# A change to a kernel

A Trainium2 kernel in raw Bass. Each change is traced through the code before it is run; then its result is given, and at the end why.

## The inputs

The reference program's inputs, by name, type and shape:

~~~text
x: float32 [16, 256, 256]
ctx_1024: float32 [16, 256, 256]
L0_attn_Wqkv: float32 [256, 768]
L0_attn_Wproj: float32 [256, 256]
L0_attn_lambda_q1: float32 [128]
L0_attn_lambda_k1: float32 [128]
L0_attn_lambda_q2: float32 [128]
L0_attn_lambda_k2: float32 [128]
L0_xattn_w_q: float32 [256, 256]
L0_xattn_w_k: float32 [256, 256]
L0_xattn_w_v: float32 [256, 256]
L0_xattn_w_o: float32 [256, 256]
L0_xattn_b_o: float32 [256]
L0_ffn_sg_w: float32 [512, 256]
L0_ffn_su_w: float32 [512, 256]
L0_ffn_sd_w: float32 [256, 512]
L0_ffn_router_w: float32 [8, 256]
L0_ffn_routing_bias: float32 [8]
L0_ffn_wg: float32 [8, 512, 256]
L0_ffn_wu: float32 [8, 512, 256]
L0_ffn_wd: float32 [8, 256, 512]
L1_attn_in_proj_w: float32 [1288, 256]
L1_attn_conv_w: float32 [768, 1, 4]
L1_attn_conv_b: float32 [768]
L1_attn_norm_w: float32 [512]
L1_attn_out_proj_w: float32 [256, 512]
L1_attn_dt_bias: float32 [8]
L1_attn_A_log: float32 [8]
L1_attn_D_param: float32 [8]
L1_xattn_Wq: float32 [256, 256]
L1_xattn_bq: float32 [256]
L1_xattn_Wk: float32 [256, 256]
L1_xattn_bk: float32 [256]
L1_xattn_Wv: float32 [256, 256]
L1_xattn_bv: float32 [256]
L1_xattn_Wo: float32 [256, 256]
L1_xattn_bo: float32 [256]
L1_ffn_wi_w: float32 [1024, 256]
L1_ffn_wo_w: float32 [256, 1024]
L1_ffn_lora_As: float32 [8, 16, 256]
L1_ffn_lora_Bs: float32 [8, 1024, 16]
L1_ffn_top_k_indices: int32 [2]
L1_ffn_top_k_values: float32 [2]
~~~

## The kernel

This version passes the check below. Parts that the changes do not touch are left out, as marked.

~~~python
import math
from contextlib import ExitStack
import numpy as np
import concourse.bass as bass
import concourse.mybir as mybir
from concourse.alu_op_type import AluOpType as ALU
ACT = mybir.ActivationFunctionType
AX = mybir.AxisListType
F32 = mybir.dt.float32
F32R = mybir.dt.float32r
BF16 = mybir.dt.bfloat16
I32 = mybir.dt.int32
U32 = mybir.dt.uint32
P = 128
B = 16
S = 256
D = 256
QT = S // P
KT = D // P
HD = 16
EPS = 1e-5
LAMBDA_INIT = 0.8 - 0.6 * math.exp(-0.3)
MASKED = -1e30
class Step:
    def __init__(self, j, c, count=B):
        self.j, self.c, self.count = j, c, count
    def at(self, d=0):
        return self.j * 2 + (self.c + d)
    def nth(self, d=0):
        return self.j + (self.c + d) // 2
    def parity(self, d=0):
        return (self.c + d) % 2
    def has(self, d):
        return not isinstance(self.j, int) or 0 <= self.at(d) < self.count
    def done(self, d=0):
        if isinstance(self.j, int):
            return min(max(self.at(d) + 1, 0), self.count)
        return self.at(d) + 1
def batches(eng, body, first, last, peel_head, peel_tail, count=B):
    lo, hi = first + peel_head, last + 1 - peel_tail
    pairs = (hi - lo) // 2
    for t in range(first, lo):
        body(Step(0, t, count))
    with eng.Fori(0, pairs) as j:
        body(Step(j, lo, count))
        body(Step(j, lo + 1, count))
    for t in range(lo + 2 * pairs, last + 1):
        body(Step(0, t, count))
def product3(pe, out, a, b, start, stop, **kw):
# ... lines 50 to 55 stand in the diff
        self.numbers = []
    def sb(self, name, shape, dt=F32):
        return self.stack.enter_context(self.nc.sbuf_tensor(f"{self.stage}_{name}", shape, dt))
    def ps(self, name, shape=(P, 512), dt=F32):
        return self.stack.enter_context(self.nc.psum_tensor(f"{self.stage}_{name}", list(shape), dt))
    def sem(self, name):
        semaphore = self.stack.enter_context(self.nc.semaphore(f"{self.stage}_{name}"))
        self.numbers.append(semaphore.num)
        return semaphore
    def sems(self, name, n=2):
        return [self.sem(f"{name}{i}") for i in range(n)]
    def block(self):
        self.stack.callback(self.clear_semaphores)
        return self.stack.enter_context(self.nc.Block())
    def clear_semaphores(self):
        with self.nc.Block() as block:
            @block.gpsimd
            def _(pool):
                first = last = None
                for number in sorted(self.numbers):
                    if first is None or number != last + 1:
                        if first is not None:
                            pool.sem_clear(range(first, last + 1))
                        first = number
                    last = number
                pool.sem_clear(range(first, last + 1))
class Lasting:
    def __init__(self, nc, stack, a):
        m = Memory(nc, stack, "lasting")
        self.a = a
        self.ident = m.sb("ident", [P, P])
        self.identb = m.sb("identb", [P, P], BF16)
        self.mask = m.sb("mask", [P, 2, P], BF16)
        self.ones = m.sb("ones", [P, 2, 32])
        self.y_out = [m.sb(f"y_out{i}", [P, QT, D]) for i in range(2)]
        self.stored = {stage: m.sems(f"stored_{stage}_") for stage in ("self", "cross", "moee", "ssm", "causal")}
        self.tables_there = m.sem("tables_there")
    def load_constants(self, sp, loaded):
        sp.dma_start(self.identb[:], self.a["identb"]).then_inc(loaded, 16)
        sp.dma_start(self.mask[:], self.a["mask"]).then_inc(loaded, 16)
        sp.dma_start(self.ones[:], self.a["ones"]).then_inc(loaded, 16)
    def wait_stored(self, eng, stage, count=B):
        for p in range(2):
            eng.wait_ge(self.stored[stage][p], (count + 1 - p) // 2 * 16)
class RowNorm:
    def __init__(self, m, x_in, x_out, y_done, y_out):
        self.m, self.y_done = m, y_done
        self.x_rows = x_in.rearrange("(b q p) d -> b p q d", q=QT, p=P)
        self.o_rows = x_out.rearrange("(b q p) d -> b p q d", q=QT, p=P)
        self.x_res = [m.sb(f"x_res{i}", [P, QT, D]) for i in range(2)]
        self.y_out = y_out
        self.r, self.stats, self.mv = m.sb("r", [P, QT, D]), m.sb("stats", [P, QT, 6]), m.sb("mv", [P, QT, 2])
        self.gate, self.var_eps, self.rstd = m.sb("gate", [P, 1]), m.sb("var_eps", [P, QT]), m.sb("rstd", [P, QT])
        self.neg_half = m.sb("neg_half", [P, QT])
        self.half_set = m.sem("half_set")
        self.res_loaded, self.stored = m.sems("res_loaded"), m.sems("stored")
        self.r_ready, self.stat_ready, self.mean_ready, self.eps_ready = (
            m.sem("r_ready"), m.sem("stat_ready"), m.sem("mean_ready"), m.sem("eps_ready"))
        self.rstd_ready, self.out_ready = m.sem("rstd_ready"), m.sem("out_ready")
    def load(self, sp, st, d):
        p = st.parity(d)
        if st.has(d - 2):
            sp.wait_ge(self.r_ready, st.done(d - 2))
        sp.dma_start(self.x_res[p][:], self.x_rows[st.at(d)]).then_inc(self.res_loaded[p], 16)
    def store(self, sp, st, d):
        sp.wait_ge(self.out_ready, st.done(d))
        sp.dma_start(self.o_rows[st.at(d)], self.y_out[st.parity(d)][:]).then_inc(self.stored[st.parity(d)], 16)
    def all_stored(self, sp):
        for p in range(2):
            sp.wait_ge(self.stored[p], B // 2 * 16)
    def residual(self, dve, st, d, banks, row_scale=None):
        n, p = st.done(d), st.parity(d)
        dve.wait_ge(self.y_done, n)
        dve.wait_ge(self.res_loaded[p], (st.nth(d) + 1) * 16)
        if st.has(d - 1):
            dve.wait_ge(self.out_ready, st.done(d - 1))
        for q in range(QT):
            if row_scale is None:
                last = dve.tensor_tensor(self.r[:, q, :], banks[q], self.x_res[p][:, q, :], ALU.add)
            else:
                last = dve.scalar_tensor_tensor(self.r[:, q, :], banks[q], row_scale[:, q:q + 1],
                                                self.x_res[p][:, q, :], ALU.mult, ALU.add)
        last.then_inc(self.r_ready, 1)
    def moments(self, dve, st, d):
        n = st.done(d)
        dve.wait_ge(self.r_ready, n)
        for q in range(QT):
# ... lines 143 to 171 left out
def cross_attention(nc, stage, x_in, x_out, ctx_t, biases, has_qkv_bias, causal, place_ahead, there, lasting, before,
                    ahead, kept=None):
    H, PAIRS = 16, 8
    TERMS = 3 * HD
    HALF = P // 2
# ... lines 177 to 179 left out
    with ExitStack() as stack:
        m = Memory(nc, stack, stage)
        w_hi = m.sb("w_hi", [P, 4, KT, D], F32R)
        w_lo = m.sb("w_lo", [P, 4, KT, D], F32R)
        ident, identb, mask, ones = lasting.ident, lasting.identb, lasting.mask, lasting.ones
# ... lines 185 to 218 left out
        max_ps = [m.ps(f"max_ps{i}", (P, 2, 512)) for i in range(2)]
# ... lines 220 to 222 left out
        qk_dram = [nc.dram_tensor(f"{stage}_qk{i}", (2, TERMS, H * S), F32, kind="Internal").ap()
# ... lines 224 to 259 left out
        def _(sp):
# ... lines 261 to 267 left out
            def load_stack(st, tile):
# ... lines 269 to 271 left out
                for ab in range(2):
                    h0 = 8 * tile + 4 * ab
                    sp.dma_start(stacks[p][ab * HALF:ab * HALF + TERMS, :, 4 * tile:4 * tile + 4, :].bitcast(F32),
                                 qk_dram[p][:, :, h0 * S:(h0 + 4) * S].rearrange("w r (h s) -> r w h s", s=S)
                                 ).then_inc(stacked[tile][p], 16)
            def save(st, which, hi, both, split, hi_ready, lo_ready, saved):
                rows = qk_dram[st.parity(3)][which].rearrange("(t e) (h c) -> (e h) t c", e=HD, c=2 * S)
                parts = split[:].rearrange("p l k s -> p l (k s)").bitcast(F32)
                sp.wait_ge(hi_ready, st.done(3))
                sp.dma_start(rows[:, hi, :], parts[:, 0, :]).then_inc(saved, 16)
                sp.wait_ge(lo_ready, st.done(3))
                sp.dma_start(rows[:, both:both + 2, :], parts).then_inc(saved, 16)
# ... lines 284 to 310 left out
        def _(pe):
# ... lines 312 to 321 left out
            def project(w, hi, lo, done):
                for f in range(KT):
                    for k in range(KT):
                        cols = slice(f * P, (f + 1) * P)
# ... lines 326 to 329 left out
            def rows_product(w, hi, lo, done):
                for q in range(QT):
                    for k in range(KT):
                        cols = slice(q * P, (q + 1) * P)
# ... lines 334 to 338 left out
                pe.wait_ge(xlo_ready, st.done(3))
                if not st.has(2):
                    pe.wait_ge(w_hi_ready, 1)
                    pe.wait_ge(w_lo_ready, 1)
                project(0, x_hi, x_lo, q_done)
            def project_k(st):
                if st.has(-2):
                    pe.wait_ge(r_ready, st.done(-2))
                elif st.has(1):
                    pe.wait_ge(v_kept, st.done(1))
                elif st.has(2):
                    pe.wait_ge(q_kept, st.done(2))
                pe.wait_ge(chi_ready, st.done(3))
                pe.wait_ge(clo_ready, st.done(3))
                if not st.has(2):
                    pe.wait_ge(k_hi_ready, 1)
                    pe.wait_ge(k_lo_ready, 1)
                project(1, c_hi[st.parity(3)], c_lo[st.parity(3)], k_done)
            def project_v(st):
                if st.has(2):
                    pe.wait_ge(q_kept, st.done(2))
                else:
                    pe.wait_ge(r_ready, st.done(-3))
                rows_product(2, c_hi[st.parity(1)], c_lo[st.parity(1)], v_done)
            def output(st):
                if st.has(1):
                    pe.wait_ge(v_kept, st.done(1))
                elif st.has(-3):
                    pe.wait_ge(r_ready, st.done(-3))
                pe.wait_ge(ohi_ready, 2 * st.done(-2))
                pe.wait_ge(olo_ready, 2 * st.done(-2))
                rows_product(3, o_hi, o_lo, y_done)
            def transpose_max(st, d, tile):
                p = st.parity(d)
                pe.wait_ge(max_kept, st.at(d) * PAIRS + 4 * tile + 4)
                pe.transpose(max_ps[1][0:H, 0, 0:P], neg_max[p][:, tile].rearrange("p a c q -> p (a c q)"),
                             ident[:]).then_inc(maxT_done, 1)
            def max_scores(st, i):
                p, (tile, par, a, col) = st.parity(1), place(i)
                if i % 4 == 0:
                    pe.wait_ge(stacked[tile][p], (st.nth(1) + 1) * 2 * 16)
                n = st.at(1) * PAIRS + i
                if i >= 2 or st.has(0):
                    pe.wait_ge(max_kept, n - 1)
                if i == 1 and st.has(0):
                    pe.wait_ge(maxT_kept, 2 * st.done(0))
                if i == 5:
                    pe.wait_ge(maxT_kept, 2 * st.at(1) + 1)
                for q in range(QT):
                    keys = P if causal and q == 0 else S
                    for ab in range(2):
                        at = slice(ab * HALF, ab * HALF + TERMS)
                        last = pe.matmul(max_ps[i % 2][:, ab, q * S:q * S + keys],
# ... lines 392 to 401 stand in the diff
                if i % 4 == 0:
                    pe.wait_ge(row_loaded[tile][p], (st.nth(0) + 1) * 32)
                n = st.at(0) * PAIRS + i
                if i >= 1 or st.has(-1):
                    pe.wait_ge(prob_ready, n)
                for j, k in enumerate((1, 0)):
                    first_q = P if causal and k == 1 else 0
                    for ab in range(2):
                        at = slice(ab * HALF, ab * HALF + TERMS + 1)
                        last = pe.matmul(score_ps[:, ab, j * S + first_q:(j + 1) * S],
                                         k_stack[p][at, col, k * P:(k + 1) * P], q_stack[p][at, col, first_q:],
                                         start=True, stop=True, skip_group_check=causal)
                last.then_inc(score_done, 1)
            def weighted(st, d, g):
                p, tile, par = st.parity(d), g // 2, g % 2
                pe.wait_ge(prob_masked if causal else prob_ready, st.at(d) * PAIRS + 2 * g + 2)
                if g == 0:
                    pe.wait_ge(v_padded, 2 * st.done(d))
                if par == 0 and (tile or st.has(d - 1)):
                    pe.wait_ge(comb_ready, st.at(d) * 2 + tile)
                for part in range(4):
                    k = part % 2
                    first_q = P if causal and k == 1 else 0
                    cols = slice((1 - k) * S + first_q, (2 - k) * S)
                    for quad in range(4):
                        rows = slice(32 * quad, 32 * quad + 32)
                        if part < 2:
                            lhs = v_pad[p][:, k, tile * 4 + quad, par, :, :].rearrange("p a e -> p (a e)")
                            out0 = 0
                        else:
                            lhs, out0 = ones[:, par, :], S
                        last = pe.matmul(out_ps[rows, out0 + first_q:out0 + S], lhs,
                                         probs[g][:, quad % 2, quad // 2, cols],
                                         start=(par == 0 and part == 0),
                                         stop=(par == 1 and part == 3), skip_group_check=True)
                last.then_inc(pv_done, 1)
            def body(st):
                for i in range(PAIRS):
                    if st.has(0):
                        scores(st, i)
                    if st.has(1):
                        max_scores(st, i)
                    if i == 0 and st.has(0):
                        transpose_max(st, 0, 1)
                    if i == 4 and st.has(1):
                        transpose_max(st, 1, 0)
                    if i == 5 and st.has(3):
                        transpose_x(st)
                    if i == 1 and st.has(-1):
                        weighted(st, -1, 3)
                    if i in (3, 5, 7) and st.has(0):
                        weighted(st, 0, i // 2 - 1)
                    if i == 0 and st.has(1):
# ... lines 455 to 464 left out
        def _(act):
# ... lines 466 to 486 left out
            def keep_max(st, d, tile):
# ... lines 488 to 490 left out
                nc.scalar.activation(max_row[:, tile, :], max_ps[1][0:H, 0, 0:P], ACT.Identity
                                     ).then_inc(maxT_kept, 1)
            def load_row(st, d, tile):
                p = st.parity(d)
                act.wait_ge(maxT_kept, st.at(d) * 2 + tile + 1)
                for ab in range(2):
                    at = ab * HALF + TERMS
                    row = q_stack[p][at:at + 1, tile * 4:(tile + 1) * 4, :].bitcast(F32)
                    act.dma_start(row.rearrange("o c (q t) -> o (c q) t", q=QT),
                                  max_row[ab * 8:(ab + 1) * 8, tile, :].bitcast(F32)
# ... lines 501 to 565 left out
        def _(dve):
# ... lines 567 to 579 left out
            def take_max(st, i):
# ... lines 581 to 584 left out
                bank = max_ps[i % 2]
                if causal:
                    dve.tensor_reduce(neg_max[p][:, tile, :, col % 4, 0:1], bank[:, :, 0:P], AX.X, ALU.max, negate=True)
                    last = dve.tensor_reduce(neg_max[p][:, tile, :, col % 4, 1:2], bank[:, :, S:2 * S], AX.X, ALU.max,
                                             negate=True)
                else:
                    last = dve.tensor_reduce(neg_max[p][:, tile, :, col % 4, :],
                                             bank[:].rearrange("p a (q k) -> p a q k", q=QT),
# ... lines 593 to 643 left out
        def _(pool):
# ... lines 645 to 665 left out
            def mask_probs(st, i):
                pool.wait_ge(prob_ready, st.at(0) * PAIRS + i + 1)
                diagonal = probs[i // 2][:, i % 2, :, P:3 * P].rearrange("p a (j t) -> p a j t", t=P)
                pool.sem_inc(inputs_there, 1)
                pool.affine_select(diagonal, diagonal, [[0, 2], [0, 2], [1, P]], ALU.is_ge, zero, base=0,
# ... lines 671 to 722 left out
def self_attention(nc, stage, x_in, x_out, weights, w_out, lambdas, coef_parts, lambda_init, lasting, aside, ahead):
    H, PAIRS, TILES, JQ, JK, GROUPS = 32, 16, 4, 32, 8, 8
    TERMS = 3 * HD
    HALF = P // 2
# ... lines 727 to 730 left out
    with ExitStack() as stack:
        m = Memory(nc, stack, stage)
# ... lines 733 to 743 left out
        ident, identb, mask, ones = lasting.ident, lasting.identb, lasting.mask, lasting.ones
# ... lines 745 to 781 left out
        max_ps = [m.ps(f"max_ps{i}", (P, 2, 512)) for i in range(2)]
# ... lines 783 to 818 left out
        def rows_of(ab, n):
            return slice(ab * HALF, ab * HALF + n)
# ... lines 821 to 825 left out
        def _(sp):
# ... lines 827 to 844 left out
            def load_queries(st, ab):
                p = st.parity(2)
                if st.has(1):
                    sp.wait_ge(max_done, st.at(1) * PAIRS + 2 + 2 * ab)
                sp.dma_start(q_raw[p][rows_of(ab, TERMS)].rearrange("r j t -> r (j t)").bitcast(F32),
                             q_dram[p][ab]).then_inc(landed[p], 16)
            sp.wait_ge(zeroed, FILLS)
            def body(st):
# ... lines 853 to 859 left out
                if st.has(2):
                    sp.wait_ge(saved, st.done(2) * SAVES)
                    for ab in range(2):
                        sp.dma_start(k_raw[p2][rows_of(ab, TERMS)].rearrange("r j t -> r (j t)").bitcast(F32),
                                     k_dram[p2][ab]).then_inc(landed[p2], 16)
# ... lines 865 to 885 left out
        def _(pe):
# ... lines 887 to 902 left out
            def features(f0, n, done):
                for f in range(n):
                    for k in range(KT):
                        cols = slice((f0 + f) * P, (f0 + f + 1) * P)
# ... lines 907 to 909 left out
            def rows_product(width, a_hi, a_lo, tiles, rhs, done):
                for q in range(QT):
                    for k in range(tiles):
                        cols = slice(q * P, (q + 1) * P)
# ... lines 914 to 916 left out
            def project_q(st, part):
                if part == 0:
                    if st.has(-1):
                        pe.wait_ge(r_ready, st.done(-1))
                    pe.wait_ge(xhi_ready, st.done(3))
                    pe.wait_ge(xlo_ready, st.done(3))
                else:
                    pe.wait_ge(q_kept, 2 * st.done(3) - 1)
                features(2 * part, 2, q_done)
            def project_k(st):
                pe.wait_ge(q_kept, 2 * st.done(3))
                features(4, 1, k_done)
            def project_v(st):
                pe.wait_ge(k_kept, st.done(3))
                rows_product(P, x_hi, x_lo, KT,
                             lambda k: (w_hi[:, k, 2 * D + P:], w_lo[:, k, 2 * D + P:]), v_done)
            def output_1(st):
                if not st.has(-1):
                    pe.wait_ge(w_lo_ready, 2)
                if st.has(3):
                    pe.wait_ge(v_kept, st.done(3))
                elif st.has(-1):
                    pe.wait_ge(r_ready, st.done(-1))
                pe.wait_ge(ohi_ready, TILES * st.done(0))
                pe.wait_ge(olo_ready, TILES * st.done(0))
                rows_product(D, o_hi, o_lo, TILES, lambda k: (wo_hi[:, k, :], wo_lo[:, k, :]), y1_done)
            def output_2(st):
                if st.has(3):
                    pe.wait_ge(xlo_ready, st.done(3))
                pe.wait_ge(yhi_ready, st.done(-1))
                pe.wait_ge(ylo_ready, st.done(-1))
                rows_product(D, y_hi, y_lo, QT,
                             lambda k: (wo_hi[:, TILES + k, :], wo_lo[:, TILES + k, :]), y_done)
            def transpose_max(st, d, tile):
                pe.wait_ge(max_kept, st.at(d) * PAIRS + 4 * tile + 4)
                pe.transpose(max_ps[1][0:2 * GROUPS, 0, 0:P], neg_max[:, tile].rearrange("p a c q -> p (a c q)"),
                             ident[:]).then_inc(maxT_done, 1)
            def max_scores(st, i):
                p, (tile, par, a, c) = st.parity(1), place(i)
                if i == 0:
                    pe.wait_ge(k_sorted, st.done(1))
                if i % 4 == 0:
                    pe.wait_ge(q_sorted[tile], st.done(1))
                n = st.at(1) * PAIRS + i
                if i >= 2 or st.has(0):
                    pe.wait_ge(max_kept, n - 1)
                if i % 4 == 1 and (i > 1 or st.has(0)):
                    pe.wait_ge(maxT_kept, st.at(1) * TILES + tile)
                for q in range(QT):
                    for ab in range(2):
                        rows = rows_of(ab, TERMS)
                        last = pe.matmul(max_ps[i % 2][:, ab, q * S:q * S + (q + 1) * P],
# ... lines 969 to 978 stand in the diff
                if i % 4 == 0:
                    pe.wait_ge(row_loaded[tile][p], (st.nth(d) + 1) * 16)
                if i >= 1 or st.has(d - 1):
                    pe.wait_ge(prob_ready, st.at(d) * PAIRS + i)
                for j, k in enumerate((1, 0)):
                    for ab in range(2):
                        rows = rows_of(ab, TERMS + 1)
                        last = pe.matmul(score_ps[:, ab, j * S + k * P:(j + 1) * S],
                                         k_stack[p][rows, tile, k * P:(k + 1) * P], q_stack[rows, 4 * tile + c, k * P:],
                                         start=True, stop=True, skip_group_check=True)
                last.then_inc(score_done, 1)
            def weighted(st, d, g):
                p, tile, par = st.parity(d), g // 2, g % 2
                pe.wait_ge(prob_masked, st.at(d) * PAIRS + 2 * g + 2)
                if g == 0:
                    pe.wait_ge(v_padded, 2 * st.done(d))
                if par == 0 and (tile or st.has(d - 1)):
                    pe.wait_ge(comb_ready, st.at(d) * TILES + tile)
                for part in range(4):
                    k = part % 2
                    first_q = P if k == 1 else 0
                    cols = slice((1 - k) * S + first_q, (2 - k) * S)
                    for quad in range(4):
                        rows = slice(32 * quad, 32 * quad + 32)
                        if part < 2:
                            lhs = v_pad[p][:, 2 * (4 * (quad // 2) + tile) + k, par, :, :].rearrange("p a e -> p (a e)")
                            out0 = 0
                        else:
                            lhs, out0 = ones[:, par, :], S
                        last = pe.matmul(out_ps[rows, out0 + first_q:out0 + S], lhs,
                                         probs[g % 4][:, quad % 2, quad // 2, cols],
                                         start=(par == 0 and part == 0),
                                         stop=(par == 1 and part == 3), skip_group_check=True)
                last.then_inc(pv_done, 1)
            def body(st):
                for i in range(PAIRS):
                    d, pair = now(st, i)
                    if st.has(d):
                        scores(st, d, pair)
                    if st.has(1):
                        max_scores(st, i)
                    if i == 0 and st.has(0):
                        transpose_max(st, 0, 3)
                    if i in (4, 8, 12) and st.has(1):
                        transpose_max(st, 1, i // 4 - 1)
                    if i in (1, 3, 5, 7, 9) and st.has(0):
                        weighted(st, 0, i // 2 + 3)
                    if i in (11, 13, 15) and st.has(1):
                        weighted(st, 1, i // 2 - 5)
                    if st.has(3):
                        if i == 0:
                            transpose_x(st)
# ... lines 1031 to 1042 left out
        def _(act):
            act.wait_ge(lam_step, 2)
            nc.scalar.activation(lam_exp[:], lam_sum[:], ACT.Exp).then_inc(lam_exp_ready, 1)
            def keep_max(st, d, tile):
# ... lines 1047 to 1049 left out
                nc.scalar.activation(max_row[:, tile, :], max_ps[1][0:2 * GROUPS, 0, 0:P], ACT.Identity
                                     ).then_inc(maxT_kept, 1)
            def load_row(st, d, tile):
                p = st.parity(d)
                act.wait_ge(maxT_kept, st.at(d) * TILES + tile + 1)
                rows = q_stack[TERMS:HALF + TERMS + 1:HALF, 4 * tile:4 * tile + 4, :].bitcast(F32)
                act.dma_start(rows.rearrange("a c (q t) -> a (c q) t", q=QT),
# ... lines 1057 to 1160 left out
        def _(dve):
# ... lines 1162 to 1192 left out
            def take_max(st, i):
# ... lines 1194 to 1197 left out
                bank = max_ps[i % 2]
                dve.tensor_reduce(neg_max[:, tile, :, c, 0:1], bank[:, :, 0:P], AX.X, ALU.max, negate=True)
                dve.tensor_reduce(neg_max[:, tile, :, c, 1:2], bank[:, :, S:2 * S], AX.X, ALU.max,
# ... lines 1201 to 1252 left out
        def _(pool):
# ... lines 1254 to 1262 left out
            def mask_probs(st, d, i):
                pool.wait_ge(prob_ready, st.at(d) * PAIRS + i + 1)
                diagonal = probs[i // 2 % 4][:, i % 2, :, P:3 * P].rearrange("p a (j t) -> p a j t", t=P)
                pool.sem_inc(inputs_there, 1)
                pool.affine_select(diagonal, diagonal, [[0, 2], [0, 2], [1, P]], ALU.is_ge, zero, base=0,
# ... lines 1268 to 1303 left out
            def split_q(st, part):
                pool.wait_ge(qhi_ready, 2 * st.done(3) - 1 + part)
                at = slice(2 * part, 2 * part + 2)
# ... lines 1307 to 1375 left out
def expert_tiles(nc, stage, x_kept, x_tiles, y_tiles, slot, weight, experts_in, experts_out,
# ... lines 1377 to 1382 left out
    with ExitStack() as stack:
        m = Memory(nc, stack, stage)
        x_tok = x_kept[:].rearrange("p b q d -> p (b q) d")
        ident, (table, rw, bias) = lasting.ident, routing
        before, ones = table[:, 0:P], table[:, P:2 * P]
# ... lines 1388 to 1396 left out
        rest, both, own, mine, place, total = e_low, e_mag, low, hit, key, (den, mag)
# ... lines 1398 to 1402 left out
        tiles, start = m.sb("tiles", [P, NE]), m.sb("start", [P, NE])
        past, count = m.sb("past", [P, ROUTED, NE]), m.sb("count", [P, ROUTED])
        tile_expert = m.sb("tile_expert", [P, ALL_TILES + 1])
        row = [m.sb(f"row{i}", [P, 2], U32) for i in range(2)]
# ... lines 1407 to 1491 left out
        def _(pe):
# ... lines 1493 to 1536 left out
            def expand(st, f):
# ... lines 1538 to 1544 left out
                for name, bank, cols in (("g", g_ps[f], gate_cols), ("u", u_ps[f], up_cols)):
                    for j in range(2):
                        for k in range(KT):
                            last = product3(pe, bank[:, j * TILE:(j + 1) * TILE],
# ... lines 1549 to 1552 left out
            def contract(st, f):
# ... lines 1554 to 1565 left out
                for q in range(TQ):
                    cols = slice(q * P, (q + 1) * P)
                    for j in range(2):
                        at = slice((2 * f + j) * D, (2 * f + j + 1) * D)
                        last = product3(pe, y_ps[p][:, q * D:(q + 1) * D],
                                        (h_hi[p][f][:, j, cols], h_lo[p][f][:, j, cols]),
                                        (out_hi[w][:, at], out_lo[w][:, at]),
                                        f == 0 and q == 0 and j == 0, f == PAIRS - 1 and j == 1, skip_group_check=True)
# ... lines 1574 to 1659 left out
        def _(dve):
# ... lines 1661 to 1665 left out
            by_token = lambda t: t[:].unsqueeze(2).broadcast_to([P, NT, NE])
            by_expert = lambda ap: ap.unsqueeze(1).broadcast_to([P, NT, NE])
# ... lines 1668 to 1708 left out
            def start_experts(src):
                chosen = src[:, NT - 1, :]
                then(dve.tensor_tensor(over[:], chosen.unsqueeze(2).broadcast_to([P, NE, DEPTH]),
                                       steps.unsqueeze(1).broadcast_to([P, NE, DEPTH]), ALU.is_gt))
# ... lines 1713 to 1732 left out
            def name_tiles(end):
                then(dve.tensor_tensor(past[:], end[:].unsqueeze(1).broadcast_to([P, ROUTED, NE]),
                                       tile_no.unsqueeze(2).broadcast_to([P, ROUTED, NE]), ALU.is_le))
# ... lines 1736 to 1884 left out
def state_space(nc, stage, y_tiles, slot, weight, routed_loaded, x_out, w_all, conv_w, conv_b, norm_w, w_out, dt_bias,
                a_log, d_cols, tri, lasting, w_loaded,
                ahead):
    N_IN, NH, HP, FT = 1288, 8, 64, 4
# ... lines 1889 to 1891 left out
    UNITS = ("B", "C", "x0", "x1", "x2", "dt", "x3", "z0", "z1", "z2", "z3")
    HALF = 6
# ... lines 1894 to 1897 left out
    with ExitStack() as stack:
        m = Memory(nc, stack, stage)
# ... lines 1900 to 1908 left out
        upto, gmask, one = triang[:, 0, :], triang[:, 0:3, :], triang[:, 1, 0:1]
        after, one_r = m.sb("after", [P, P], F32R), m.sb("one_r", [P, P], F32R)
# ... lines 1911 to 1956 left out
        steps_ready, turned = m.sem("steps_ready"), m.sem("turned")
# ... lines 1958 to 2003 left out
        def _(pe):
# ... lines 2005 to 2026 left out
            def project(n, i):
# ... lines 2028 to 2030 left out
                hi, lo, bank = x_hi[jp % 2], x_lo[jp % 2], in_ps[k % 2]
# ... lines 2032 to 2037 left out
                cols, out = ((slice(DT0, N_IN), bank[0:NH, :]) if name == "dt" else
                             (slice(COLUMN[name] * P, (COLUMN[name] + 1) * P), bank[:]))
# ... lines 2040 to 2043 left out
            def turn_steps(n):
# ... lines 2045 to 2047 left out
                bank = in_ps[(len(UNITS) * jp + UNITS.index("dt")) % 2]
                pe.wait_ge(steps_ready, jp + 1)
                for q in range(2 * QT):
                    last = pe.transpose(bank[:, q * NH:(q + 1) * NH], steps[:, q * P:(q + 1) * P], ident[0:NH, 0:NH])
                last.then_inc(turned, 1)
# ... lines 2053 to 2081 left out
            def to_rows(b):
                pe.wait_ge(silu_ready, 3 * (b // 2) + 3)
                for q in range(QT):
                    if b:
                        pe.wait_ge(decay_ready, 6 * b - 1 + q)
                    for f in range(FT):
                        cols = slice((b % 2 * QT + q) * P, (b % 2 * QT + q + 1) * P)
                        last = pe.transpose(e_ps[q][:, f * P:(f + 1) * P], xs[:, b // 2 % 2, f, cols], ident[:])
                    last.then_inc(rows_done, 1)
            def mix(n, blk):
# ... lines 2092 to 2097 left out
                for f in range(2):
                    for half in range(2):
                        h = 4 * blk + 2 * f + half
                        rows, cols = slice(half * HP, (half + 1) * HP), slice(h * HP, (h + 1) * HP)
                        out = y_ps[blk][rows, f * S:(f + 1) * S]
                        kw = dict(skip_group_check=True)
# ... lines 2104 to 2107 left out
            def output(b):
# ... lines 2109 to 2116 left out
                for q in range(QT):
                    cols = slice(q * P, (q + 1) * P)
                    for f in range(FT):
                        last = product3(pe, xT_ps[:, q * D:(q + 1) * D], (y_hi[:, f, cols], y_lo[:, f, cols]),
                                        (wo_hi[:, f, :], wo_lo[:, f, :]), f == 0, f == FT - 1)
                        if q == 0:
                            t, f0 = f // 2, f % 2 * 2
                            for g in (f0, f0 + 1):
                                one_sum = pe.matmul(g_ps[:, 448 + t:449 + t], square[:, g, t * P:(t + 1) * P], one,
                                                    start=g == 0, stop=g == FT - 1, skip_group_check=True)
# ... lines 2127 to 2184 left out
        def _(act):
# ... lines 2186 to 2196 left out
            def copy_steps(n):
# ... lines 2198 to 2201 left out
                if jp:
                    act.wait_ge(turned, jp)
# ... lines 2204 to 2355 left out
        def matrices(eng, n, u, ready):
            eng.wait_ge(decay_ready, 6 * n + u + 1)
            eng.wait_ge(gm_ready, n + 1)
            eng.tensor_tensor(mat[:, u, :, :], mat[:, u, :, :],
                              gm[:, u // 2, :].unsqueeze(1).broadcast_to([P, 4, P]), ALU.mult).then_inc(ready, 1)
        @block.vector
        def _(dve):
# ... lines 2363 to 2376 left out
            def spread(ap):
                return ap.unsqueeze(2).broadcast_to([P, NH, HP])
# ... lines 2379 to 2419 left out
            def time_steps(n):
# ... lines 2421 to 2423 left out
                bank = in_ps[(len(UNITS) * jp + UNITS.index("dt")) % 2]
                dve.wait_ge(turned, jp + 1)
                if jp:
                    dve.wait_ge(dt_ready, jp)
                dve.tensor_tensor(v[:], bank[:, 0:2 * QT * NH].rearrange("p (q h) -> p q h", h=NH),
                                  bias[:].unsqueeze(1).broadcast_to([P, 2 * QT, NH]), ALU.add).then_inc(v_ready, 1)
            def exponent_terms(n):
# ... lines 2431 to 2437 left out
                dve.tensor_tensor(a[:], dt[:], aneg[:].unsqueeze(1).broadcast_to([P, 2 * QT, NH]),
# ... lines 2439 to 2446 left out
            def high_terms(b):
                if b:
                    dve.wait_ge(e_done, 6 * b)
                for q in range(QT):
                    dve.tensor_tensor(rhs_hi[:, q, :, :], upto.unsqueeze(1).broadcast_to([P, NH, P]),
                                      a_hi[:, b % 2 * QT + q, :].bitcast(F32).unsqueeze(2).broadcast_to([P, NH, P]),
# ... lines 2453 to 2588 left out
        def _(pool):
# ... lines 2590 to 2625 left out
            def low_terms(b, q):
# ... lines 2627 to 2630 left out
                pool.tensor_tensor(rhs_lo[:, q, :, :], upto.unsqueeze(1).broadcast_to([P, NH, P]),
                                   a_lo[:, b % 2 * QT + q, :].bitcast(F32).unsqueeze(2).broadcast_to([P, NH, P]),
                                   ALU.mult).then_inc(rlo_ready, 1)
            def split_y(n, half):
                if half == 0:
# ... lines 2636 to 2638 left out
                f = slice(2 * half, 2 * half + 2)
# ... lines 2640 to 2690 left out
class FeedForwardInputs:
    F, FT, RANK = 1024, 8, 16
    def __init__(self, nc, stack, a):
        m = Memory(nc, stack, "given")
# ... lines 2695 to 2713 left out
def lora_feed_forward(nc, stage, x_in, x_out, given, lasting):
# ... lines 2715 to 2717 left out
    TERMS = 3 * SPAN
    BLOCKS = 2 * KT
    with ExitStack() as stack:
        m = Memory(nc, stack, stage)
# ... lines 2722 to 2761 left out
        def block_of(n):
            return n // 2, slice(n % 2 * 512, n % 2 * 512 + 512)
# ... lines 2764 to 2778 left out
        def _(pe):
# ... lines 2780 to 2786 left out
            rows, signed = (t[:].rearrange("p t k r -> p (t k r)") for t in pick)
            for d in range(KT):
                last = pe.matmul(u_ps[:, d * TERMS:(d + 1) * TERMS], a_in[:, d * P:(d + 1) * P], rows,
# ... lines 2790 to 2818 left out
            def expand(st, f):
# ... lines 2820 to 2827 left out
                for j in range(2):
                    cols = slice((2 * f + j) * P, (2 * f + j + 1) * P)
                    for k in range(KT):
                        last = product3(pe, z_ps[f][:, j * S:(j + 1) * S],
                                        (wm_hi[:, k, cols], wm_lo[:, k, cols]),
                                        (x_hi[p][:, k, :], x_lo[p][:, k, :]), j == 0 and k == 0, j == 1 and k == KT - 1,
                                        skip_group_check=True)
                last.then_inc(z_done, 1)
            def add_delta(st, f):
# ... lines 2837 to 2842 left out
                for j in range(2):
                    cols = slice((2 * f + j) * P, (2 * f + j + 1) * P)
                    last = pe.matmul(z_ps[f][:, j * S:(j + 1) * S], b_terms[:, cols], u_terms[p][:],
                                     start=False, stop=True, skip_group_check=True)
                last.then_inc(delta_done, 1)
            def contract(st, d, f):
# ... lines 2849 to 2856 left out
                for q in range(QT):
                    cols = slice(q * P, (q + 1) * P)
# ... lines 2859 to 2945 left out
        def _(dve):
# ... lines 2947 to 2972 left out
            def lower_b():
                dve.wait_ge(bhi_ready, 1)
                third = slice(2 * SPAN, TERMS)
                for f in range(2):
                    cols = slice(f * 512, (f + 1) * 512)
# ... lines 2978 to 2980 left out
            def lower_u(st, d):
                p, second = st.parity(d), slice(SPAN, 2 * SPAN)
# ... lines 2983 to 3031 left out
                        lower_wo(f)
                    if st.has(0):
                        n = st.at(0) * PAIRS + f
                        pool.wait_ge(ghi_ready, n + 1)
                        g_free(pool, st, f)
                        pool.tensor_tensor(g_lo[f][:].rearrange("p j s -> p (j s)"), g_full[f % 2][:],
                                           g_hi[f][:].bitcast(F32).rearrange("p j s -> p (j s)"),
                                           ALU.subtract).then_inc(glo_ready, 1)
                    if f < 2 and st.has(0) and not st.has(-1):
                        lower_wo(f + 2)
                    if f == 2 and st.has(-1):
                        norm.inverse_root(pool, st, -1)
            run(pool, body)
def decoder(nc, a, out):
    rows = B * S
    mid = [nc.dram_tensor(f"mid{i}", (rows, D), F32, kind="Internal").ap() for i in range(3)]
    x_tiles = nc.dram_tensor("x_tiles", (ALL_TILES * TILE, D), F32, kind="Internal").ap()
    with ExitStack() as stack:
        slots_filled = stack.enter_context(nc.semaphore("slots_filled"))
        swdge = [stack.enter_context(nc.semaphore(f"swdge_{n}"))
                 for n in ("first0", "first1", "second0", "second1", "scattered", "gathered0", "gathered1", "gathered2")]
        slots = x_tiles[SHARED * TILE:, :].rearrange("(b r) d -> b (r d)", b=B).rearrange("b (p c) -> b p c", p=P)
        lasting = Lasting(nc, stack, a)
        context = a["ctx_t"][0].rearrange("(k p) s -> p k s", p=P)
        ahead_of_use = Memory(nc, stack, "ahead")
        front = ahead_of_use.sb("front", [P, KT * STATE_IN])
        cross_there, shared_there, state_there, causal_there = (
            ahead_of_use.sem(name) for name in ("cross_there", "shared_there", "state_there", "causal_there"))
        def cross_ahead(sp):
            sp.dma_start(attention_weights(front[:]), a["cross0_w"]).then_inc(cross_there, 16)
            sp.dma_start(first_context(front[:]), context).then_inc(cross_there, 16)
        def fill_slots(sp, st):
            sp.dma_start(slots[st.at(0)], a["zeros"]).then_inc(slots_filled, 16)
        self_attention(nc, "self", a["x"], mid[0], a["self_w"], a["self_wo"], a["lambdas"], a["coef_parts"],
                       LAMBDA_INIT, lasting, fill_slots, cross_ahead)
        back = ahead_of_use.sb("back", [P, 2 * KT * FF + FF // P * D])
        cross_experts_and_state_space(nc, mid[0], x_tiles, mid[1], slots_filled, swdge, front[:], back[:], cross_there,
                                      shared_there, state_there, causal_there, lasting, a)
        given = FeedForwardInputs(nc, stack, a)
        cross_attention(nc, "causal", mid[1], mid[2], a["ctx_t"], a["cross1_b"], True, True, back[:], causal_there,
                        lasting, "ssm", given.load)
        lora_feed_forward(nc, "ffn", mid[2], out, given, lasting)
def layout(inputs):
    g = {k: np.asarray(v) for k, v in inputs.items()}
    def kmajor(w):
        return w.reshape(-1, P, w.shape[1]).transpose(1, 0, 2)
    def columns(v):
        return v.reshape(-1, P).T
    def expert(*parts):
        return np.concatenate([kmajor(w.T).reshape(P, -1) for w in parts], axis=1)
    i = np.arange(P)
    a = {}
    a["x"] = g["x"].reshape(B * S, D)
    a["ctx_t"] = g["ctx_1024"].transpose(0, 2, 1)
    a["zeros"] = np.zeros((P, ROUTED * TILE // B * D // P), np.float32)
    a["ident"] = np.eye(P, dtype=np.float32)
    a["identb"] = np.eye(P).astype(mybir.dt.np(BF16))
    masked = np.where(i[:, None] > i[None, :], MASKED, 0.0)
    a["mask"] = np.stack([masked, masked.T], 1).astype(mybir.dt.np(BF16))
    a["ones"] = np.broadcast_to(np.repeat(np.eye(2), HD, axis=1), (P, 2, 2 * HD)).astype(np.float32)
    upto = (i[:, None] <= i[None, :]).astype(np.float32)
    one = np.ones((P, P), np.float32)
    a["tri"] = np.stack([upto, one, upto, 1 - upto, one], 1)
    w_proj = g["L0_attn_Wproj"]
    quad, pair, feature = i // 32, (i % 32) // HD, i % HD
    f, kf = np.arange(2 * D), np.arange(P)
    self_order = np.concatenate([(4 * (f % 8) + f // P) * HD + (f % P) // 8, 2 * D + (kf % 8) * HD + kf // 8,
                                 2 * D + P + kf])
    a["self_w"] = kmajor(g["L0_attn_Wqkv"][:, self_order])
    a["self_wo"] = np.stack([w_proj[(8 * (quad // 2) + 2 * t + quad % 2) * HD + feature] for t in range(4)]
                            + [w_proj[P * q + i] for q in range(QT)], 1)
    a["lambdas"] = np.stack([g["L0_attn_lambda_" + n] for n in ("q1", "k1", "q2", "k2")])
    a["coef_parts"] = np.stack([(1 - LAMBDA_INIT) * (pair == 0), -(1 - LAMBDA_INIT) * (pair == 1)],
                               1).astype(np.float32)
    f = np.arange(D)
    qk_order = (2 * (f % 8) + f // P) * HD + (f % P) // 8
    def cross_weights(q, k, v, o):
        return np.stack([kmajor(q[:, qk_order]), kmajor(k[:, qk_order]), kmajor(v), kmajor(o)], 1)
    a["cross0_w"] = cross_weights(*(g["L0_xattn_w_" + n].T for n in "qkvo"))
    b_o = g["L0_xattn_b_o"]
    a["cross0_b"] = np.stack([np.zeros_like(b_o), b_o])
    a["cross1_w"] = cross_weights(*(g["L1_xattn_W" + n].T for n in "qkvo"))
    a["cross1_b"] = np.stack([g["L1_xattn_bv"], g["L1_xattn_bo"]])
    a["cross1_cols"] = np.concatenate([columns(g["L1_xattn_bq"][qk_order]), columns(g["L1_xattn_bk"][qk_order])], 1)
    a["router"] = kmajor(g["L0_ffn_router_w"].T)
    a["router_bias"] = g["L0_ffn_routing_bias"]
    a["experts_in"] = np.concatenate([expert(g["L0_ffn_sg_w"], g["L0_ffn_su_w"])]
                                     + [expert(g["L0_ffn_wg"][e], g["L0_ffn_wu"][e]) for e in range(NE)], 0)
    a["experts_out"] = np.concatenate([expert(g["L0_ffn_sd_w"])] + [expert(g["L0_ffn_wd"][e]) for e in range(NE)], 0)
    tables = np.zeros((P, 4 * P), np.float32)
    tables[:, 0:P] = i[:, None] < i[None, :]
    tables[:, P:2 * P] = 1
    tables[:, 2 * P:2 * P + NE] = NE - np.arange(NE)
    tables[:, 2 * P + NE:2 * P + NE + DEPTH] = TILE * np.arange(DEPTH)
    tables[:, 2 * P + NE + DEPTH:2 * P + NE + DEPTH + ROUTED] = np.arange(ROUTED)
    tables[:, 3 * P] = i
    a["moe_tables"] = tables
    a["ssm_w"] = kmajor(g["L1_attn_in_proj_w"].T)
    a["conv_w"] = g["L1_attn_conv_w"].reshape(-1, P, 4).transpose(1, 0, 2)
    a["conv_b"] = columns(g["L1_attn_conv_b"])
    a["norm_w"] = columns(g["L1_attn_norm_w"])
    a["ssm_wo"] = kmajor(g["L1_attn_out_proj_w"].T)
    a["dt_bias"], a["a_log"] = g["L1_attn_dt_bias"], g["L1_attn_A_log"]
    a["d_cols"] = columns(np.repeat(g["L1_attn_D_param"], 64))
    a["wi"] = kmajor(g["L1_ffn_wi_w"].T)
    a["wo"] = kmajor(g["L1_ffn_wo_w"].T)
    a["lora_a"] = g["L1_ffn_lora_As"].reshape(P, D)
    a["lora_b"] = g["L1_ffn_lora_Bs"].transpose(0, 2, 1).reshape(P, -1)
    a["top_idx"], a["top_val"] = g["L1_ffn_top_k_indices"], g["L1_ffn_top_k_values"]
    a["expert_of_row"] = (i // 16).astype(np.float32)[:, None]
    same_rank = (i[:, None] % 16 == np.arange(16)[None, :]).astype(np.float32)
    a["rank_of_row"] = np.broadcast_to(same_rank[:, None], (P, 3, 16))
    return {k: np.ascontiguousarray(v) for k, v in a.items()}
def kernel(**inputs):
# ... lines 3146 to 3155 left out
~~~

## The check

Each version is built for the chip and then run in the instruction-level simulator with its race detector on. The run must end, and the outputs must be finite and agree with the reference within bounds. A version can fail by a data race, a semaphore race, a deadlock, NaN or inf, wrong values, a read of memory that it has not written, or a refusal by the build. The simulator fills memory that was never written with NaN and refuses most reads of bytes that still belong to an earlier tile.

## Change 1, to the kernel above

~~~diff
--- before.py
+++ after.py
@@ -50,6 +50,11 @@
     pe.matmul(out, a[0], b[0], start=start, stop=False, **kw)
     pe.matmul(out, a[0], b[1], start=False, stop=False, **kw)
     return pe.matmul(out, a[1], b[0], start=False, stop=stop, **kw)
+def mask_half(pe, bank, identb, mask, half):
+    rows, first = slice(half * P // 2, (half + 1) * P // 2), half * P // 2
+    diagonal = bank.rearrange("p (j t) -> p j t", t=P)[:, 0::3, first:]
+    return pe.matmul(diagonal, identb[rows, :], mask[rows, 1, first:].unsqueeze(1).broadcast_to([P // 2, 2, P - first]),
+                     start=False, stop=True, skip_group_check=True)
 class Memory:
     def __init__(self, nc, stack, stage):
         self.nc, self.stack, self.stage = nc, stack, stage
@@ -392,10 +397,9 @@
                                          q_stack[p][at, col, q * P:(q + 1) * P], k_stack[p][at, col, 0:keys],
                                          start=not causal or q == 0, stop=True, skip_group_check=True)
                 if causal:
-                    for ab in range(2):
-                        diagonal = max_ps[i % 2][:, ab, :].rearrange("p (j t) -> p j t", t=P)[:, 0::3, :]
-                        last = pe.matmul(diagonal, identb[:], mask[:, 1, :].unsqueeze(1).broadcast_to([P, 2, P]),
-                                         start=False, stop=True, skip_group_check=True)
+                    for half in range(2):
+                        for ab in range(2):
+                            last = mask_half(pe, max_ps[i % 2][:, ab ^ half, :], identb, mask, ab)
                 last.then_inc(max_done, 1)
             def scores(st, i):
                 p, (tile, par, a, col) = st.parity(0), place(i)
@@ -969,10 +973,9 @@
                                          q_stack[rows, 4 * tile + c, q * P:(q + 1) * P],
                                          k_stack[p][rows, tile, 0:(q + 1) * P],
                                          start=q == 0, stop=True, skip_group_check=True)
-                for ab in range(2):
-                    diagonal = max_ps[i % 2][:, ab, :].rearrange("p (j t) -> p j t", t=P)[:, 0::3, :]
-                    last = pe.matmul(diagonal, identb[:], mask[:, 1, :].unsqueeze(1).broadcast_to([P, 2, P]),
-                                     start=False, stop=True, skip_group_check=True)
+                for half in range(2):
+                    for ab in range(2):
+                        last = mask_half(pe, max_ps[i % 2][:, ab ^ half, :], identb, mask, ab)
                 last.then_inc(max_done, 1)
             def scores(st, d, i):
                 p, (tile, par, a, c) = st.parity(d), place(i)
~~~

### Trace

1. Hunks in order.
 - Hunk 1 adds `mask_half(pe, bank, identb, mask, half)`. It is one matmul with 64 contraction rows, reading `identb[rows, :]` and `mask[rows, 1, first:]` and writing columns of a 512-wide PSUM bank with `start=False`.
 - Hunk 2, cross `max_scores`, causal branch: two 128-row mask matmuls become four 64-row ones on `max_ps[i % 2]`, with the bank index `ab ^ half`.
 - Hunk 3 makes the same replacement in self `max_scores`.
 - No semaphore, tile or shape declaration changes; `last.then_inc(max_done, 1)` stays.

2. Values. The host sets `a["mask"] = np.stack([masked, masked.T], 1)`, so `mask[r, 1, t]` is -1e30 where t > r. The product gives out[m, t] = sum over r of ident[r, m] * mask[r, 1, t].
 - half 0: rows 0:64, `first` = 0, columns 0:128. Partitions 0..63 receive their mask row and partitions 64..127 receive zero.
 - half 1: rows 64:128, `first` = 64, columns 64:128. Partitions 64..127 receive their mask row. Their columns 0..63 need nothing, since t > r >= 64 never holds there.
 Together the two halves add exactly the old mask.

3. Coverage of banks by the loop, as (half, ab) -> bank `ab ^ half`, rows of `ab`:
 - M1 (0,0): bank 0, rows 0:64.
 - M2 (0,1): bank 1, rows 64:128.
 - M3 (1,0): bank 1, rows 0:64.
 - M4 (1,1): bank 0, rows 64:128.
 Each bank gets both row halves once. The last argument is `ab`, which becomes `half` in the function, so the shadowed name does no harm. Values agree with the old code.

4. Shapes and legality. `bank.rearrange("p (j t) -> p j t", t=P)` on [128, 512] gives j = 4; `0::3` picks blocks 0 and 3. The output is [128, 2, 128] or [128, 2, 64], at most 256 fp32 columns in one bank. The moving operand is `unsqueeze(1).broadcast_to([64, 2, P - first])`, also 256 or 128 columns. Both inputs are bf16 in SBUF and start at partition 0 or 64. The Trainium skill on the TensorEngine allows row positions 0/32/64/96, so 0 and 64 are legal starts and nothing is refused on that ground.

5. Are the bits set where `start=False` accumulates? In self, q=0 runs with `start=q == 0` on columns 0:128 and q=1 with start off on columns 256:512. Blocks 0 (0:128) and 3 (384:512) are both written, over all 128 output partitions. In the causal stage q=0 has `keys` = P and q=1 has `keys` = S: the same columns. M1..M4 therefore add to set bits; no stale data is involved.

6. Who writes the operands? `load_constants` sends `identb` and `mask` by DMA, and both were read in full by the old matmul at this same place. The new reads are subsets in the same program position, so the same earlier wait governs them. That wait sits in omitted lines, but the position of the first read has not moved.

7. Does the single increment cover all four? `last` is M4. The skill's TensorEngine page says matmuls start and end in program order even across row tiles, so M4's completion implies M1..M3. `take_max` on VectorE is thus ordered after all writes, and the later reuse through `max_kept` is unaffected.

8. Neighbours on TensorE by row tile. A 64-row operand at partition 0 uses the lower row groups; one at 64 uses the upper ones. The score matmuls before the mask use `slice(ab * HALF, ab * HALF + TERMS)`, 48 rows at 0 or 64, and write bank `ab`. Lower tile goes to bank 0, upper tile to bank 1, always. In the old code the mask matmul had 128 rows and occupied every row group, so it could not run beside a tile matmul.
 Now by hand for i = 0 (`max_ps[0]`), q = 1:
 - S ab=0: lower, bank 0. S ab=1: upper, bank 1.
 - M1: lower, bank 0. M2: upper, bank 1. Each continues the row tile that last wrote its bank, so neither crosses.
 - M3: lower, bank 1. Its row groups are freed by M1, while M2 on the upper groups is the matmul just before it.

9. Question: does anything keep M2 and M3 apart? Both write block 0 and block 3 of bank 1, on all 128 partitions. M2 covers columns 64:128 of each block (128 streamed columns); M3 covers 0:128 (256 columns), so bytes overlap as well as the bank. Nothing between them is a wait: the inner loop issues them back to back. Queue order gives only in-order starts and ends; matmuls in different row groups run concurrently, with starts about 4 ns apart by that page. M1 streams 256 columns and M2 128, so M2 may be finishing by the time the lower tile is free; even so, its completion before M3's first write is ordered by nothing.

10. Further pairs. M4 (upper, bank 0) against M1 (lower, bank 0): M3 stands between, but M3 is on the lower tile and does not hold M4, which starts once the upper tile is free after M2's 128 columns. M1 streams 256 columns, so M4 could reach bank 0 while M1's tail is still being written. M2's own bank mates are on its own tile. So the `ab ^ half` swap keeps adjacent pairs M1/M2 and M3/M4 in separate banks, but the turnover between the two rounds is exposed: M2/M3 in bank 1 and M1/M4 in bank 0.

11. The skill's PSUM page warns of exactly this: two TensorE writes from different row tiles of one tiling mode into one bank × quadrant raise `PSUM_COLLISION`, and software must synchronise them. The case repeats for i = 1 (`max_ps[1]`), a middle i = 8 and i = 15 in self, and for i = 0..7 in the causal stage. The first occurrence is the first `max_scores` of self attention. The next user of either bank pair waits on `max_kept`, or in `transpose_max` on `max_kept` too, so no new conflict arises there.

12. Weighing. Values, coverage, flags, operand legality and the semaphore count all close. What stays open is two row tiles of TensorE writing one PSUM bank with no wait between the two rounds, M2 then M3 (and M1 then M4). It is met in the first pair of self attention. The forecast is a reported PSUM bank conflict; the chance of a pass rests on the detector taking queue order on TensorE as sufficient.

Verdict before the run: it fails with a data race (chance of passing: 30 in 100).

### Result

The version failed with a data race.

~~~text
PsumBankConflict: PSUM bank conflict (core 0): PE WRITE(self_max_ps0) and the earlier PE WRITE(self_max_ps0) both use PSUM bank 1, partitions 0-31, and nothing orders them: the earlier instruction is PE instruction #98 and engine PE is only synchronized with PE instructions through #92. PSUM collision: two Tensor Engine matmuls from different row tiles (stationary operands at SBUF partitions 64 and 0, tiling mode 64x128) write the same PSUM bank quadrant (partitions 0-127 and 0-127) without ordering. The PE array runs different row tiles of one tiling mode concurrently; on trn2 this is NRT error 1004 (PSUM_COLLISION) at 4 or more fp32 columns per matmul and silently wrong sums at 1-2 columns.
Prior Instruction I-524 :  PE Matmult out=[dt.float32@self_max_ps0_set+576:[[1024, 128], [384, 2], [1, 64]]] in=[dt.bfloat16@lasting_mask_set+16576:[[256, 64], [0, 2], [1, 64]], dt.bfloat16@lasting_identb_set+8192:[[128, 64], [1, 128]]] start_tensor_calc=False stop_tensor_calc=True tile_size=(64, 128) tile_position=(64, 0) 
Current Instruction I-525 :  PE Matmult out=[dt.float32@self_max_ps0_set+512:[[1024, 128], [384, 2], [1, 128]]] in=[dt.bfloat16@lasting_mask_set+128:[[256, 64], [0, 2], [1, 128]], dt.bfloat16@lasting_identb_set:[[128, 64], [1, 128]]] start_tensor_calc=False stop_tensor_calc=True tile_size=(64, 128) tile_position=(0, 0) 
~~~

## Trying a fix

Steps 9 to 11 found it. M2 is I-524, rows 64, `self_max_ps0_set+576`; M3 is I-525, rows 0, `+512`, both bank 1. The earlier is #98, synchronized only through #92. Both `max_scores` loops need a completion wait between rounds, which also orders M1 before M4.

~~~diff
--- before.py
+++ after.py
@@ -187,4 +187,5 @@
         w_hi = m.sb("w_hi", [P, 4, KT, D], F32R)
         w_lo = m.sb("w_lo", [P, 4, KT, D], F32R)
+        half_masked = m.sem("half_masked") if causal else None
         ident, identb, mask, ones = lasting.ident, lasting.identb, lasting.mask, lasting.ones
         w_all, bqk = attention_weights(place_ahead), bias_columns(place_ahead)
@@ -401,4 +402,7 @@
                         for ab in range(2):
                             last = mask_half(pe, max_ps[i % 2][:, ab ^ half, :], identb, mask, ab)
+                        if half == 0:
+                            last.then_inc(half_masked, 1)
+                            pe.wait_ge(half_masked, n + 1)
                 last.then_inc(max_done, 1)
             def scores(st, i):
@@ -821,4 +825,5 @@
             tile, par, a = i // 4, (i % 4) // 2, i % 2
             return tile, par, a, 2 * a + par
+        half_masked = m.sem("half_masked")
         def rows_of(ab, n):
             return slice(ab * HALF, ab * HALF + n)
@@ -977,4 +982,7 @@
                     for ab in range(2):
                         last = mask_half(pe, max_ps[i % 2][:, ab ^ half, :], identb, mask, ab)
+                    if half == 0:
+                        last.then_inc(half_masked, 1)
+                        pe.wait_ge(half_masked, n + 1)
                 last.then_inc(max_done, 1)
             def scores(st, d, i):
~~~

M2 raises `half_masked` on completion, and the wait for `n + 1` holds M3 and M4 until M1, M2 and the score matmuls are done. Each pair adds one increment, so the count stays exact in the rolled loops and the wait cannot deadlock. The new risks are the semaphore total, since left-out lines declare most of them, and a further bank conflict that the first one hid. Both look small. Chance of passing: 85 in 100.

The patched version passed the check.

The run confirms that the patched kernel passes the whole check; it was not run on a chip. The patch cures the fault: `pe.wait_ge(half_masked, n + 1)` makes the second round start only after the first has completed. It gives up any overlap between the two rounds and keeps the split into half-row matmuls and the pairing in separate banks. The self and causal hunks were not tried apart. The try gave no count of the semaphores: that their total was a small risk rested on left-out lines, and was a guess until the run.

## Why change 1 failed

The deciding rule is on the Trainium skill's PSUM page and in the message: different row tiles of one tiling mode may not write one bank quadrant at the same time, and software must order them. TensorE queue order does not supply that order. Before the change the mask matmul used all 128 rows, so no two mask matmuls lay in different row tiles. On a chip the page gives error 1004 at 4 or more columns, so harm; not run there.

The trace in hindsight. The forecast was right, and step 9 decided it: it names the second and third mask matmuls, bank 1 and the missing wait, as the message does.

Step 10 is false where it says M3 "does not hold M4, which starts once the upper tile is free". The TensorE page has matmuls start in program order, so M4 cannot start before M3, which itself follows M1 on the lower tile. The bank 0 pair is still two row tiles with no wait, but its overlap is narrower than claimed. No run shows it, and in the patched version the wait between the rounds orders that pair too. Step 10 is also false where it says "M2's own bank mates are on its own tile": M3 writes bank 1 from the lower tile, as step 9 has it.

Step 6 is loose where it says both tiles "were read in full": the old matmul read `mask[:, 1, :]`, one half of `mask`, though the new reads are still subsets of it. Step 6 also rested on left-out waits. The result settles step 12's doubt: queue order on TensorE did not satisfy the detector.

To carry over. When one full-height matmul is split into partial-row matmuls, list the row tile and PSUM bank of each in issue order. Where a bank quadrant passes from one row tile to another of the same tiling mode, put a completion wait between the two writes, or avoid the case by keeping one row tile per bank quadrant.
